# A change to a kernel

A Trainium2 kernel in raw Bass. Each change is traced through the code before it is run; then its result is given, and at the end why.

## The inputs

The reference program's inputs, by name, type and shape:

~~~text
x: float32 [16, 128, 128]
fside_Bx1x1024x16_0: float32 [16, 1, 128, 16]
cond_1024: float32 [16, 128]
L0_cond_W: float32 [128, 128]
L0_cond_fc_bias: float32 [128]
L0_ffn_W1: float32 [512, 128]
L0_ffn_b1: float32 [512]
L0_ffn_W2: float32 [128, 512]
L0_ffn_b2: float32 [128]
L1_cond_Wxz: float32 [128, 128]
L1_cond_bxz: float32 [128]
L1_cond_Whz: float32 [128, 128]
L1_cond_bhz: float32 [128]
L1_cond_Wxr: float32 [128, 128]
L1_cond_bxr: float32 [128]
L1_cond_Whr: float32 [128, 128]
L1_cond_bhr: float32 [128]
L1_cond_Wxh: float32 [128, 128]
L1_cond_bxh: float32 [128]
L1_cond_Whh: float32 [128, 128]
L1_cond_bhh: float32 [128]
L1_cond_Whq: float32 [128, 128]
L1_cond_bhq: float32 [128]
L1_ffn_router_w: float32 [32, 128]
L1_ffn_router_b: float32 [32]
L1_ffn_weights1: float32 [32, 128, 32]
L1_ffn_bias1: float32 [32, 32]
L1_ffn_weights2: float32 [32, 32, 128]
L1_ffn_bias2: float32 [32, 128]
~~~

## The kernel

This version passes the check below. Parts that the changes do not touch are left out, as marked.

~~~python
from contextlib import ExitStack
import numpy as np
import concourse.bass as bass
from concourse import mybir
F32 = mybir.dt.float32
BF16 = mybir.dt.bfloat16
F16 = mybir.dt.float16
U32 = mybir.dt.uint32
ALU = mybir.AluOpType
ACT = mybir.ActivationFunctionType
AX = mybir.AxisListType
B, T, C = 16, 128, 128
R = 16
FF = 4 * C
NF = FF // C
E, HE = 32, 32
NE = E * HE // 128
STEPS = 16
K = T // STEPS
N = STEPS * B
EPS = 1e-5
LOW_RANK_SCALE = 1.0 / (C * R)
OFF = 1e30
V_FC, V_COND, V_B1, V_B2, V_BHQ, V_E1 = 0, 1, 1 + B, 1 + B + NF, 2 + B + NF, 3 + B + NF
NV = V_E1 + NE
WXR, WXZ, WXH, WHR, WHZ, WHH, WHQ = range(7)
GATES = 3
def cols(k, n=N):
    return slice(k * n, (k + 1) * n) if isinstance(k, int) else bass.ds(k * n, n)
def build(nc, xT, vT, early, vectors, ffn, gru, gate_bias, consts, expand, router,
          w1, w2, bias2, outT):
    ctx = ExitStack()
    with ctx:
        def sb(name, shape, dt=F32):
            return ctx.enter_context(nc.sbuf_tensor(name, shape, dt))
        def bank(name):
            return ctx.enter_context(nc.psum_tensor(name, [128, 512], F32))
        def sem(name):
            return ctx.enter_context(nc.semaphore(name))
# ... lines 40 to 42 left out
        vec = sb("vec", [128, NV])
        ffn_sb = sb("ffn_sb", [128, 2, FF])
        gru_sb = sb("gru_sb", [128, 7, C])
        gb_sb = sb("gb_sb", [3, 2, GATES, C])
        const_sb = sb("const_sb", [128, 128 + 96 + 3])
        expand_sb = sb("expand_sb", [E, NE * 128])
        router_sb = sb("router_sb", [128, 2, E])
        w1_sb = sb("w1_sb", [128, NE * 128])
        w2_sb = sb("w2_sb", [128, NE, C])
        b2_sb = sb("b2_sb", [96, C])
        weff = sb("weff", [128, B, C])
# ... lines 54 to 74 left out
        w1_hi = sb("w1_hi", [128, NE * 128], F16)
        w1_lo = sb("w1_lo", [128, NE * 128], F16)
        w2_hi = sb("w2_hi", [128, NE, C], F16)
        w2_lo = sb("w2_lo", [128, NE, C], F16)
        router_hi = sb("router_hi", [128, E], F16)
        router_lo = sb("router_lo", [128, E], F16)
        ident = sb("ident", [128, 128], BF16)
        expand_off = sb("expand_off", [E, NE * 128], BF16)
        b2res = sb("b2res", [96, 2, C])
        b2part = sb("b2part", [96, 3, C], BF16)
        b2pick = sb("b2pick", [96, 2, C], BF16)
        bias2_3 = sb("bias2_3", [96, C], BF16)
        x1 = sb("x1", [128, T * B])
# ... lines 88 to 92 left out
        hist = sb("hist", [128, 2, N])
        y_sb = sb("y_sb", [128, N])
        y_hi = sb("y_hi", [128, N], F16)
        y_lo = sb("y_lo", [128, N], F16)
        lg = sb("lg", [128, 2, E])
        top = sb("top", [128, 2, 8])
        idx = sb("idx", [128, 2, 8], U32)
        pen = sb("pen", [128, 2, 96], BF16)
        penT = sb("penT", [E, N], BF16)
        maskT = sb("maskT", [96, N], BF16)
        res = sb("res", [128, 2, N])
        r_sb = sb("r_sb", [128, 2, B])
        z_sb = sb("z_sb", [128, 2, B])
        cand = sb("cand", [128, 2, B])
        keep = sb("keep", [128, 2, B])
# ... lines 108 to 113 left out
        R_bank = [bank("R0"), bank("R1")]
        ZH_bank = [bank("ZH0"), bank("ZH1")]
        F_bank = [bank("F0"), bank("F1")]
        O_bank = bank("O")
        L_bank = bank("L")
        vv_bank = [F_bank[0], F_bank[1], R_bank[0], R_bank[1]]
        pre_bank = [ZH_bank[0], ZH_bank[1], O_bank, L_bank]
        maskT_ps = L_bank[:, 320:320 + N // 2].bitcast(BF16)
        x_in = [sem(f"x_in{i}") for i in range(4)]
        v_in, early_in, vec_in, ffn_in, gru_in = (sem(n) for n in
            ("v_in", "early_in", "vec_in", "ffn_in", "gru_in"))
        gb_in, const_in, expand_in, router_in, w1_in, w2_in, b2_in = (sem(n) for n in
            ("gb_in", "const_in", "expand_in", "router_in", "w1_in", "w2_in", "b2_in"))
        ones_set = sem("ones_set")
# ... lines 128 to 131 left out
        gb_step, b2_step, ident_made, expand_made = (sem(n) for n in
            ("gb_step", "b2_step", "ident_made", "expand_made"))
# ... lines 134 to 136 left out
        whq_mm, y2_made, logit_mm, logits_made, top_made, idx_made, pen_made = (sem(n) for n in
            ("whq_mm", "y2_made", "logit_mm", "logits_made", "top_made", "idx_made", "pen_made"))
        turn_mm, masks_made, exp_hid_mm, exp_relu, exp_out_mm, res_made, out_sent = (sem(n) for n in
            ("turn_mm", "masks_made", "exp_hid_mm", "exp_relu", "exp_out_mm", "res_made", "out_sent"))
# ... lines 141 to 151 left out
            ("g_hi_made", "g_lo_made", "x1_hi_made", "x1_lo_made"))
        ffn_hi, ffn_lo, exp_hi, exp_lo, y_hi_made, y_lo_made = (sem(n) for n in
            ("ffn_hi", "ffn_lo", "exp_hi", "exp_lo", "y_hi_made", "y_lo_made"))
        block = ctx.enter_context(nc.Block())
        def hist_col(par, t):
            if t < 0:
                par, t = 1 - par, STEPS - 1
            return hist[:, par, t * B:(t + 1) * B]
        @block.sync
        def _(sp):
            sp.dma_start(v_sb[:], vT).then_inc(v_in, 16)
            for i in range(4):
                sp.dma_start(x_sb[:, 4 * i:4 * i + 4, :], xT[:, 4 * i:4 * i + 4, :]).then_inc(x_in[i], 16)
            sp.dma_start(router_sb[:], router).then_inc(router_in, 16)
            sp.dma_start(w2_sb[:], w2).then_inc(w2_in, 16)
            sp.dma_start(b2_sb[:], bias2).then_inc(b2_in, 16)
            def store(f, par):
                sp.wait_ge(res_made, f + 1)
                sp.dma_start(outT[:, cols(f)], res[:, par, :]).then_inc(out_sent, 16)
                sp.wait_ge(out_sent, 16 * f + 16)
            for f in range(K):
                store(f, f % 2)
        @block.gpsimd
        def _(pool):
            pool.dma_start(gb_sb[:], gate_bias).then_inc(gb_in, 16)
            pool.dma_start(const_sb[:], consts).then_inc(const_in, 16)
            nc.gpsimd.memset(ones[:], 1.0).then_inc(ones_set, 1)
            nc.gpsimd.memset(ones3[:], 1.0).then_inc(ones_set, 1)
            def g_low(n):
                pool.wait_ge(g_hi_made, n)
                nc.gpsimd.tensor_tensor(g_lo[:, cols(n)], g[:, cols(n)], g_hi[:, cols(n)],
                                        ALU.subtract).then_inc(g_lo_made, 1)
            def x1_low(n):
                pool.wait_ge(x1_hi_made, n)
                nc.gpsimd.tensor_tensor(x1_lo[:], x1[:, cols(n)], x1_hi[:], ALU.subtract).then_inc(x1_lo_made, 1)
            def ffn_low(n, j):
                pool.wait_ge(ffn_hi, (n - 1) * NF + j + 1)
                nc.gpsimd.tensor_tensor(hid_lo[:, j, :], hid[:, j % 2, :], hid_hi[:, j, :],
                                        ALU.subtract).then_inc(ffn_lo, 1)
            def y_low(q):
                pool.wait_ge(y_hi_made, q + 1)
                nc.gpsimd.tensor_tensor(y_lo[:], y_sb[:], y_hi[:], ALU.subtract).then_inc(y_lo_made, 1)
            def expert_low(q, c):
                pool.wait_ge(exp_hi, q * NE + c + 1)
                nc.gpsimd.tensor_tensor(hid_lo[:, c % 4, :], hid[:, c % 2, :], hid_hi[:, c % 4, :],
                                        ALU.subtract).then_inc(exp_lo, 1)
            pool.wait_ge(gb_in, 16)
            pool.wait_ge(const_in, 16)
            flat = gb_sb[:].rearrange("p s g c -> p s (g c)")
# ... lines 201 to 219 left out
            def chunk(k, first, experts, ffn, more_g):
                if ffn:
                    ffn_low(k + 1, 0)
                if experts:
                    y_low(k - 1)
                if ffn:
                    for j in range(1, NF):
                        ffn_low(k + 1, j)
                    x1_low(k + 1)
                if more_g:
                    g_low(k + 2)
                if first:
                    for hi_made, full, hi, lo in ((w1_hi_made, w1_sb[:], w1_hi[:], w1_lo[:]),
                                                  (w2_hi_made, w2_sb[:], w2_hi[:], w2_lo[:]),
                                                  (router_hi_made, router_sb[:, 0, :], router_hi[:], router_lo[:])):
                        pool.wait_ge(hi_made, 1)
                        nc.gpsimd.tensor_tensor(lo, full, hi, ALU.subtract).then_inc(w_lo_made, 1)
                if experts:
                    for c in range(NE):
                        expert_low(k - 1, c)
            chunk(0, True, False, True, True)
            for k in range(1, K - 1):
                chunk(k, False, True, True, k + 2 < K)
            chunk(K - 1, False, True, False, False)
            y_low(K - 1)
            for c in range(NE):
                expert_low(K - 1, c)
        @block.scalar
        def _(act):
            act.dma_start(wt_sb[:], early).then_inc(early_in, 16)
            act.dma_start(vec[:], vectors).then_inc(vec_in, 16)
            act.dma_start(ffn_sb[:], ffn).then_inc(ffn_in, 16)
            act.dma_start(gru_sb[:], gru).then_inc(gru_in, 16)
            act.dma_start(expand_sb[:], expand).then_inc(expand_in, 16)
            act.dma_start(w1_sb[:], w1).then_inc(w1_in, 16)
            def ffn_hidden_relu(n, j):
                act.wait_ge(ffn_hid_mm, n * NF + j + 1)
                if j >= 2:
                    if isinstance(n, int) and n == 0:
                        act.wait_ge(ffn0_out, j - 1)
                    else:
                        act.wait_ge(ffn_lo, (n - 1) * NF + j - 1)
                nc.scalar.activation(hid[:, j % 2, :], F_bank[j % 2][:, 0:N], ACT.Relu,
                                     bias=vec[:, V_B1 + j:V_B1 + j + 1]).then_inc(ffn_relu, 1)
            def y_evacuate(q):
                act.wait_ge(whq_mm, q + 1)
                nc.scalar.activation(y_sb[:], L_bank[:, 0:N], ACT.Identity,
                                     bias=vec[:, V_BHQ:V_BHQ + 1]).then_inc(y2_made, 1)
            def expert_relu(q, c):
                act.wait_ge(exp_hid_mm, q * NE + c + 1)
                if c >= 2:
                    act.wait_ge(exp_lo, q * NE + c - 1)
                nc.scalar.activation(hid[:, c % 2, :], F_bank[c % 2][:, 0:N], ACT.Relu,
                                     bias=vec[:, V_E1 + c:V_E1 + c + 1]).then_inc(exp_relu, 1)
            for i in range(4):
                act.wait_ge(pre_made, i + 1)
                nc.scalar.activation(g[:].rearrange("p (t b) -> p b t", b=B)[:, 4 * i:4 * i + 4, :],
                                     pre[:, i % 2, :, :], ACT.Gelu).then_inc(g_made, 1)
            for j in range(NF):
                ffn_hidden_relu(0, j)
            def gru_chunk(k, par, experts, ffn):
                for t in range(STEPS):
                    p = t % 2
                    act.wait_ge(r_mm, k * STEPS + t + 1)
                    nc.scalar.activation(r_sb[:, p, :], R_bank[par][:, t * B:(t + 1) * B],
                                         ACT.Sigmoid).then_inc(r_made, 1)
                    act.wait_ge(z_mm, k * STEPS + t + 1)
                    nc.scalar.activation(z_sb[:, p, :], ZH_bank[par][:, t * B:(t + 1) * B],
                                         ACT.Sigmoid).then_inc(z_made, 1)
                    if experts and t == 1:
                        y_evacuate(k - 1)
                    act.wait_ge(cand_mm, k * STEPS + t + 1)
                    nc.scalar.activation(cand[:, p, :], ZH_bank[par][:, N + t * B:N + (t + 1) * B],
                                         ACT.Tanh).then_inc(cand_made, 1)
                    if ffn and t < NF:
                        ffn_hidden_relu(k + 1, t)
                    if experts and 7 <= t < 7 + NE:
                        expert_relu(k - 1, t - 7)
            gru_chunk(0, 0, False, True)
            for k in range(1, K - 1):
                gru_chunk(k, k % 2, True, True)
            gru_chunk(K - 1, (K - 1) % 2, True, False)
            y_evacuate(K - 1)
            for c in range(NE):
                expert_relu(K - 1, c)
        @block.vector
        def _(dve):
            def x1_evacuate(n):
# ... lines 308 to 311 left out
                nc.vector.scalar_tensor_tensor(
# ... lines 313 to 315 left out
                    in1=x_sb[:, :, cols(n, STEPS)].rearrange("p b t -> p t b"),
                    op0=ALU.add, op1=ALU.add).then_inc(x1_made, 1)
            def logits(q):
                dve.wait_ge(logit_mm, q + 1)
                nc.vector.tensor_tensor(
                    lg[:], L_bank[:, N:N + 2 * E].rearrange("p (i e) -> p i e", i=2),
                    router_sb[:, 1:2, :].broadcast_to([128, 2, E]), ALU.add).then_inc(logits_made, 1)
            def best_logit(q):
                dve.wait_ge(logits_made, q + 1)
                for i in range(2):
                    nc.vector.max(top[:, i, :], lg[:, i, :]).then_inc(top_made, 1)
# ... lines 327 to 339 left out
            def finish(f, par):
                dve.wait_ge(exp_out_mm, f * NE + NE)
                if not isinstance(f, int) or f >= 2:
                    dve.wait_ge(out_sent, f * 16 - 16)
                nc.vector.scalar_tensor_tensor(out=res[:, par, :], in0=O_bank[:, 0:N], scalar=0.0,
                                               in1=x1[:, cols(f)], op0=ALU.max,
                                               op1=ALU.add).then_inc(res_made, 1)
            def g_high(n):
                nc.vector.tensor_copy(g_hi[:, cols(n)], g[:, cols(n)]).then_inc(g_hi_made, 1)
            def x1_high(n):
                dve.wait_ge(x1_made, n + 1)
                nc.vector.tensor_copy(x1_hi[:], x1[:, cols(n)]).then_inc(x1_hi_made, 1)
            def ffn_high(n, j):
                dve.wait_ge(ffn_relu, n * NF + j + 1)
                nc.vector.tensor_copy(hid_hi[:, j, :], hid[:, j % 2, :]).then_inc(ffn_hi, 1)
            def y_high(q):
                dve.wait_ge(y2_made, q + 1)
                nc.vector.tensor_copy(y_hi[:], y_sb[:]).then_inc(y_hi_made, 1)
            def expert_high(q, c):
                dve.wait_ge(exp_relu, q * NE + c + 1)
                if c >= 4:
                    dve.wait_ge(exp_out_mm, q * NE + c - 3)
                nc.vector.tensor_copy(hid_hi[:, c % 4, :], hid[:, c % 2, :]).then_inc(exp_hi, 1)
            dve.wait_ge(vec_in, 16)
            nc.vector.tensor_scalar(seq_bias[:], vec[:, V_COND:V_COND + B], vec[:, V_FC:V_FC + 1], None,
                                    ALU.add).then_inc(bias_made, 1)
            h0 = vec[:, V_COND:V_COND + B]
            nc.vector.tensor_copy(hist[:, 1, (STEPS - 1) * B:N], h0).then_inc(h_made, 1)
            nc.vector.tensor_copy(m_p[:, 0, 0, :], h0).then_inc(m_hi, 1)
            dve.wait_ge(m_hi, 1)
            nc.vector.tensor_tensor(m_p[:, 0, 1, :], h0, m_p[:, 0, 0, :], ALU.subtract).then_inc(m_lo, 1)
            def effective_weights(i):
                dve.wait_ge(vv_mm, i + 1)
                nc.vector.scalar_tensor_tensor(
                    out=weff[:, 4 * i:4 * i + 4, :],
                    in0=vv_bank[i][:].rearrange("p (b c) -> p b c", b=4), scalar=LOW_RANK_SCALE,
                    in1=wt_sb[:].rearrange("p (o c) -> p o c", o=1).broadcast_to([128, 4, C]),
                    op0=ALU.mult, op1=ALU.add).then_inc(weff_made, 1)
            def pre_activations(i):
                dve.wait_ge(pre_mm, i + 1)
# ... lines 380 to 419 left out
            dve.wait_ge(gru_in, 16)
            nc.vector.tensor_copy(gru_hi[:], gru_sb[:, 0:WHQ, :]).then_inc(gru_hi_made, 1)
            dve.wait_ge(gru_hi_made, 1)
            nc.vector.tensor_tensor(gru_lo[:], gru_sb[:, 0:WHQ, :], gru_hi[:], ALU.subtract).then_inc(gru_lo_made, 1)
            dve.wait_ge(g_made, 4)
            g_high(1)
            x1_evacuate(0)
            def router_constants(t):
                if t == 1:
                    nc.vector.tensor_copy(ident[:], const_sb[:, 0:128]).then_inc(ident_made, 1)
                if t == 2:
                    dve.wait_ge(expand_in, 16)
                    nc.vector.tensor_scalar(expand_off[:], expand_sb[:], OFF, None, ALU.mult).then_inc(expand_made, 1)
                if t == 3:
                    dve.wait_ge(w1_in, 16)
                    nc.vector.tensor_copy(w1_hi[:], w1_sb[:]).then_inc(w1_hi_made, 1)
                if t == 4:
                    dve.wait_ge(w2_in, 16)
                    nc.vector.tensor_copy(w2_hi[:], w2_sb[:]).then_inc(w2_hi_made, 1)
                if t == 6:
                    nc.vector.tensor_copy(router_hi[:], router_sb[:, 0, :]).then_inc(router_hi_made, 1)
                    dve.wait_ge(b2_in, 16)
                    nc.vector.tensor_copy(b2part[:, 0, :], b2_sb[:]).then_inc(b2_step, 1)
                if t == 7:
                    dve.wait_ge(b2_step, 1)
                    nc.vector.tensor_tensor(b2res[:, 0, :], b2_sb[:], b2part[:, 0, :], ALU.subtract).then_inc(b2_step, 1)
                if t == 8:
                    dve.wait_ge(b2_step, 2)
                    nc.vector.tensor_copy(b2part[:, 1, :], b2res[:, 0, :]).then_inc(b2_step, 1)
                if t == 9:
                    dve.wait_ge(b2_step, 3)
                    nc.vector.tensor_tensor(b2res[:, 1, :], b2res[:, 0, :], b2part[:, 1, :], ALU.subtract).then_inc(b2_step, 1)
                if t == 10:
                    dve.wait_ge(b2_step, 4)
                    nc.vector.tensor_copy(b2part[:, 2, :], b2res[:, 1, :]).then_inc(b2_step, 1)
                if t == 11:
                    dve.wait_ge(b2_step, 5)
                    for i in range(3):
                        rows = slice(32 * i, 32 * i + 32)
                        nc.vector.tensor_copy(bias2_3[rows, :], b2part[rows, i, :]).then_inc(b2_step, 1)
            def gru_chunk(k, par, first, experts, ffn, fin, more_g):
                for t in range(STEPS):
                    p, q = t % 2, (t + 1) % 2
                    h_old, h_new = hist_col(par, t - 1), hist_col(par, t)
                    step = k * STEPS + t
                    dve.wait_ge(h_made, step + 1)
                    dve.wait_ge(r_made, step + 1)
                    nc.vector.tensor_tensor(rh_p[:, p, 0, :], r_sb[:, p, :], h_old, ALU.mult).then_inc(rh_hi, 1)
                    nc.vector.tensor_tensor(rh[:, p, :], r_sb[:, p, :], h_old, ALU.mult).then_inc(rh_full, 1)
                    dve.wait_ge(rh_full, step + 1)
                    nc.vector.tensor_tensor(rh_p[:, p, 1, :], rh[:, p, :], rh_p[:, p, 0, :],
                                            ALU.subtract).then_inc(rh_lo, 1)
                    dve.wait_ge(z_made, step + 1)
                    nc.vector.tensor_tensor(zh_p[:, q, 0, :], z_sb[:, p, :], h_old, ALU.mult).then_inc(zh_hi, 1)
                    nc.vector.tensor_tensor(zh[:, q, :], z_sb[:, p, :], h_old, ALU.mult).then_inc(zh_full, 1)
                    nc.vector.tensor_scalar(keep[:, p, :], z_sb[:, p, :], -1.0, 1.0,
                                            ALU.mult, ALU.add).then_inc(keep_made, 1)
                    dve.wait_ge(zh_full, step + 1)
                    nc.vector.tensor_tensor(zh_p[:, q, 1, :], zh[:, q, :], zh_p[:, q, 0, :],
                                            ALU.subtract).then_inc(zh_lo, 1)
                    dve.wait_ge(keep_made, step + 1)
                    dve.wait_ge(cand_made, step + 1)
                    nc.vector.tensor_tensor(m_p[:, q, 0, :], keep[:, p, :], cand[:, p, :], ALU.mult).then_inc(m_hi, 1)
                    nc.vector.tensor_tensor(m[:, q, :], keep[:, p, :], cand[:, p, :], ALU.mult).then_inc(m_full, 1)
                    dve.wait_ge(m_full, step + 1)
                    nc.vector.tensor_tensor(m_p[:, q, 1, :], m[:, q, :], m_p[:, q, 0, :],
                                            ALU.subtract).then_inc(m_lo, 1)
                    nc.vector.tensor_tensor(h_new, zh[:, q, :], m[:, q, :], ALU.add).then_inc(h_made, 1)
                    if first:
                        router_constants(t)
                    if fin and t == 0:
                        finish(k - 2, par)
                    if ffn and t < NF:
                        ffn_high(k + 1, t)
                    if experts:
                        if t == 1:
                            y_high(k - 1)
                        if t == 3:
                            logits(k - 1)
                            best_logit(k - 1)
                        if t == 4:
                            best_expert(k - 1)
                            penalties(k - 1)
                        if t == 6:
                            masks(k - 1)
                        if 7 <= t < 7 + NE:
                            expert_high(k - 1, t - 7)
                    if ffn and t == 5:
                        x1_evacuate(k + 1)
                        x1_high(k + 1)
                    if more_g and t == 6:
                        g_high(k + 2)
            dve.wait_ge(router_in, 16)
            gru_chunk(0, 0, True, False, True, False, True)
            gru_chunk(1, 1, False, True, True, False, True)
            for k in range(2, K - 1):
                gru_chunk(k, k % 2, False, True, True, True, k + 2 < K)
            gru_chunk(K - 1, (K - 1) % 2, False, True, False, True, False)
            y_high(K - 1)
            finish(K - 2, K % 2)
            logits(K - 1)
            best_logit(K - 1)
            best_expert(K - 1)
            penalties(K - 1)
            masks(K - 1)
            for c in range(NE):
                expert_high(K - 1, c)
            finish(K - 1, (K - 1) % 2)
        @block.tensor
        def _(pe):
            mm = nc.tensor.matmul
            def three(out, w_hi, w_lo, a_hi, a_lo, stop, wait_lo=None, shared=False):
                mm(out, w_lo, a_hi, start=False, stop=False, skip_group_check=shared)
                mm(out, w_hi, a_hi, start=False, stop=False, skip_group_check=shared)
                if wait_lo:
                    pe.wait_ge(*wait_lo)
                return mm(out, w_hi, a_lo, start=False, stop=stop, skip_group_check=shared)
# ... lines 537 to 553 left out
            def project(n, par, gate):
                out = [R_bank[par][:, 0:N], ZH_bank[par][:, 0:N], ZH_bank[par][:, N:2 * N]][gate]
                mm(out, gbias3[:, gate * C:(gate + 1) * C], ones3[:], start=(gate < 2), stop=False,
                   skip_group_check=True)
                if isinstance(n, int) and n == 0:
                    mm(out, gru_sb[:, WXR + gate, :], x1[:, cols(0)], start=False, stop=False,
                       skip_group_check=True)
                    return
                if gate == 0:
                    pe.wait_ge(x1_hi_made, n)
                three(out, gru_hi[:, WXR + gate, :], gru_lo[:, WXR + gate, :], x1_hi[:], x1_lo[:], False,
                      (x1_lo_made, n) if gate == 0 else None, shared=True)
            def whq(q, par):
                mm(L_bank[:, 0:N], gru_sb[:, WHQ, :], hist[:, par, :], start=True, stop=True).then_inc(whq_mm, 1)
            def router_logits(q):
                pe.wait_ge(y_lo_made, q + 1)
                for i in range(2):
# ... lines 571 to 573 left out
                    ins = mm(out, y_hi[:, tok], router_lo[:], start=False, stop=True)
                ins.then_inc(logit_mm, 1)
            def turn_masks(q):
                pe.wait_ge(pen_made, 2 * q + 2)
                for i in range(2):
                    ins = nc.tensor.transpose(maskT_ps[0:96, i * 128:(i + 1) * 128], pen[:, i, :], ident[:])
                ins.then_inc(turn_mm, 1)
            def expert_hidden(q, c):
                if c == 0:
                    pe.wait_ge(masks_made, 2 * q + 2)
                if c >= 2:
                    pe.wait_ge(exp_relu, q * NE + c - 1)
                mm(F_bank[c % 2][:, 0:N], expand_off[:, c * 128:(c + 1) * 128], penT[:], start=True, stop=False)
                block_c = slice(c * 128, (c + 1) * 128)
                three(F_bank[c % 2][:, 0:N], w1_hi[:, block_c], w1_lo[:, block_c], y_hi[:], y_lo[:],
                      True).then_inc(exp_hid_mm, 1)
            def expert_out(q, c):
                if c == 0:
                    mm(O_bank[:, 0:N], bias2_3[:], maskT[:], start=True, stop=False)
                pe.wait_ge(exp_hi, q * NE + c + 1)
                three(O_bank[:, 0:N], w2_hi[:, c, :], w2_lo[:, c, :], hid_hi[:, c % 4, :], hid_lo[:, c % 4, :],
                      c == NE - 1, (exp_lo, q * NE + c + 1)).then_inc(exp_out_mm, 1)
            def product(out, gate, part, low=False):
                if not low:
                    mm(out, gru_lo[:, WHR + gate, :], part, start=False, stop=False, skip_group_check=True)
                return mm(out, gru_hi[:, WHR + gate, :], part, start=False, stop=low, skip_group_check=True)
            def low_rank(i):
                for b in range(4 * i, 4 * i + 4):
                    ins = mm(vv_bank[i][:, (b % 4) * C:(b % 4 + 1) * C], v_sb[:, b, :], v_sb[:, b, :],
                             start=True, stop=True)
                ins.then_inc(vv_mm, 1)
            def pre_product(i):
                pe.wait_ge(weff_made, i + 1)
                pe.wait_ge(x_in[i], 16)
                for b in range(4 * i, 4 * i + 4):
                    ins = mm(pre_bank[i][:, (b % 4) * T:(b % 4 + 1) * T], weff[:, b, :], x_sb[:, b, :],
                             start=True, stop=True)
                ins.then_inc(pre_mm, 1)
            pe.wait_ge(v_in, 16)
            low_rank(0)
# ... lines 614 to 644 left out
                project(0, 0, gate)
            pe.wait_ge(gru_lo_made, 1)
            pe.wait_ge(wq16_made, 1)
            def gru_chunk(k, par, first, experts, ffn, fin):
                for t in range(STEPS):
                    q = t % 2
                    step = k * STEPS + t
                    at = slice(t * B, (t + 1) * B)
                    r_out, z_out = R_bank[par][:, at], ZH_bank[par][:, at]
                    if not (first and t == 0):
                        pe.wait_ge(zh_lo, step)
                        product(r_out, 0, zh_p[:, q, 0, :])
                        product(r_out, 0, zh_p[:, q, 1, :], low=True)
                    pe.wait_ge(m_hi, step + 1)
                    product(r_out, 0, m_p[:, q, 0, :])
                    if not (first and t == 0):
                        product(z_out, 1, zh_p[:, q, 0, :])
                        product(z_out, 1, zh_p[:, q, 1, :], low=True)
                    product(z_out, 1, m_p[:, q, 0, :])
                    pe.wait_ge(m_lo, step + 1)
                    product(r_out, 0, m_p[:, q, 1, :], low=True).then_inc(r_mm, 1)
                    product(z_out, 1, m_p[:, q, 1, :], low=True).then_inc(z_mm, 1)
                    if ffn and t < NF:
                        ffn_hidden(k + 1, t)
                    if experts and t == 3:
                        router_logits(k - 1)
                    if experts and t == 6:
                        turn_masks(k - 1)
                    if experts and 7 <= t < 7 + NE:
                        expert_hidden(k - 1, t - 7)
                    if ffn and t == 15:
                        project(k + 1, 1 - par, 2)
                    pe.wait_ge(z_made, step + 1)
                    pe.wait_ge(rh_hi, step + 1)
                    c_out = ZH_bank[par][:, N + t * B:N + (t + 1) * B]
                    product(c_out, 2, rh_p[:, q, 0, :])
                    pe.wait_ge(rh_lo, step + 1)
                    product(c_out, 2, rh_p[:, q, 1, :], low=True).then_inc(cand_mm, 1)
                    if experts and t == 0:
                        whq(k - 1, 1 - par)
                    if fin and t == 1:
                        pe.wait_ge(res_made, k - 1)
                    if ffn and 1 <= t < 1 + NF:
                        ffn_out(k + 1, t - 1)
                    if ffn and t == 6:
                        project(k + 1, 1 - par, 0)
                    if ffn and t == 7:
                        project(k + 1, 1 - par, 1)
                    if experts and 8 <= t < 8 + NE:
                        expert_out(k - 1, t - 8)
            gru_chunk(0, 0, True, False, True, False)
            for s, n in ((ident_made, 1), (expand_made, 1), (w_lo_made, 3), (b2_step, 8)):
                pe.wait_ge(s, n)
            gru_chunk(1, 1, False, True, True, False)
            for k in range(2, K - 1):
                gru_chunk(k, k % 2, False, True, True, True)
            gru_chunk(K - 1, (K - 1) % 2, False, True, False, True)
            pe.wait_ge(h_made, K * STEPS + 1)
            whq(K - 1, (K - 1) % 2)
            router_logits(K - 1)
            turn_masks(K - 1)
            expert_hidden(K - 1, 0)
            expert_hidden(K - 1, 1)
            pe.wait_ge(res_made, K - 1)
            for c in range(NE):
                expert_out(K - 1, c)
                if c + 2 < NE:
                    expert_hidden(K - 1, c + 2)
def kernel(x, fside_Bx1x1024x16_0, cond_1024, L0_cond_W, L0_cond_fc_bias, L0_ffn_W1, L0_ffn_b1,
           L0_ffn_W2, L0_ffn_b2, L1_cond_Wxz, L1_cond_bxz, L1_cond_Whz, L1_cond_bhz, L1_cond_Wxr,
           L1_cond_bxr, L1_cond_Whr, L1_cond_bhr, L1_cond_Wxh, L1_cond_bxh, L1_cond_Whh, L1_cond_bhh,
# ... lines 716 to 723 left out
    arrays = {
# ... lines 725 to 733 left out
        "consts": np.concatenate([np.eye(128, dtype=f32), np.tile(np.arange(E, dtype=f32), (128, 3)),
                                  np.eye(128, 3, dtype=f32)], 1),
        "expand": np.repeat(np.eye(E, dtype=f32), HE, axis=1),
        "router": np.stack([a(L1_ffn_router_w).T, np.stack([a(L1_ffn_router_b)] * 128)], 1),
        "w1": a(L1_ffn_weights1).transpose(1, 0, 2).reshape(C, E * HE),
        "w2": a(L1_ffn_weights2).reshape(NE, 128, C).transpose(1, 0, 2),
        "bias2": np.concatenate([a(L1_ffn_bias2)] * 3, 0),
    }
    arrays = {n: np.ascontiguousarray(v) for n, v in arrays.items()}
    nc = bacc.Bacc("TRN2", target_bir_lowering=False, num_devices=1)
    args = [nc.dram_tensor(n, v.shape, mybir.dt.from_np(v.dtype), kind="ExternalInput").ap()
            for n, v in arrays.items()]
    out = nc.dram_tensor("outT", (C, T * B), F32, kind="ExternalOutput").ap()
# ... lines 747 to 750 left out
~~~

## The check

Each version is built for the chip and then run in the instruction-level simulator with its race detector on. The run must end, and the outputs must be finite and agree with the reference within bounds. A version can fail by a data race, a semaphore race, a deadlock, NaN or inf, wrong values, a read of memory that it has not written, or a refusal by the build. The simulator fills memory that was never written with NaN and refuses most reads of bytes that still belong to an earlier tile. The race detector takes semaphore waits and drains, with what follows from them, as order. Queue order serves between TensorE's matmuls and transposes, except in the row-tile case below; on another engine it does not order a compute instruction's write after an earlier compute instruction's read, whatever the distance. It also counts as data races, when nothing orders them, two engines on one PSUM bank and 32-partition quadrant, reads included; two matmuls from different row tiles of one tiling mode into one bank and quadrant; and two Pool instructions in which different Q7 cores both read or both write the same 16 partitions, the cores being counted from each operand's start partition. A wait on an engine's compute instruction covers its earlier compute instructions. Most reads of SBUF or PSUM bytes last written under another tensor's name are refused, padding included.

## Change 1, to the kernel above

~~~diff
--- before.py
+++ after.py
@@ -28,7 +28,7 @@
 def cols(k, n=N):
     return slice(k * n, (k + 1) * n) if isinstance(k, int) else bass.ds(k * n, n)
 def build(nc, xT, vT, early, vectors, ffn, gru, gate_bias, consts, expand, router,
-          w1, w2, bias2, outT):
+          w1, w2, bias1, bias2, outT):
     ctx = ExitStack()
     with ctx:
         def sb(name, shape, dt=F32):
@@ -47,6 +47,7 @@
         const_sb = sb("const_sb", [128, 128 + 96 + 3])
         expand_sb = sb("expand_sb", [E, NE * 128])
         router_sb = sb("router_sb", [128, 2, E])
+        b1_sb = sb("b1_sb", [1, NE * 128])
         w1_sb = sb("w1_sb", [128, NE * 128])
         w2_sb = sb("w2_sb", [128, NE, C])
         b2_sb = sb("b2_sb", [96, C])
@@ -79,7 +80,9 @@
         router_hi = sb("router_hi", [128, E], F16)
         router_lo = sb("router_lo", [128, E], F16)
         ident = sb("ident", [128, 128], BF16)
-        expand_off = sb("expand_off", [E, NE * 128], BF16)
+        expand_off = sb("expand_off", [E + 3, NE * 128], BF16)
+        b1res = sb("b1res", [1, 2, NE * 128])
+        b1part = sb("b1part", [1, 3, NE * 128], BF16)
         b2res = sb("b2res", [96, 2, C])
         b2part = sb("b2part", [96, 3, C], BF16)
         b2pick = sb("b2pick", [96, 2, C], BF16)
@@ -101,6 +104,17 @@
         penT = sb("penT", [E, N], BF16)
         maskT = sb("maskT", [96, N], BF16)
         res = sb("res", [128, 2, N])
+        y_last = sb("y_last", [128, 2, 128])
+        y_last_hi = sb("y_last_hi", [128, 2, 128], F16)
+        y_last_lo = sb("y_last_lo", [128, 2, 128], F16)
+        lg_last = sb("lg_last", [128, 2, E])
+        top_last = sb("top_last", [128, 2, 8])
+        idx_last = sb("idx_last", [128, 2, 8], U32)
+        pen_last = sb("pen_last", [128, 2, 96], BF16)
+        penT_last = sb("penT_last", [E + 3, 2, 128], BF16)
+        maskT_last = sb("maskT_last", [96, 2, 128], BF16)
+        hid_last_hi = sb("hid_last_hi", [128, 2, NE, 128], F16)
+        hid_last_lo = sb("hid_last_lo", [128, 2, NE, 128], F16)
         r_sb = sb("r_sb", [128, 2, B])
         z_sb = sb("z_sb", [128, 2, B])
         cand = sb("cand", [128, 2, B])
@@ -119,6 +133,8 @@
         vv_bank = [F_bank[0], F_bank[1], R_bank[0], R_bank[1]]
         pre_bank = [ZH_bank[0], ZH_bank[1], O_bank, L_bank]
         maskT_ps = L_bank[:, 320:320 + N // 2].bitcast(BF16)
+        last_hid_bank = [R_bank[0], ZH_bank[0], F_bank[0], F_bank[1]]
+        last_out_bank = [R_bank[1], ZH_bank[1]]
         x_in = [sem(f"x_in{i}") for i in range(4)]
         v_in, early_in, vec_in, ffn_in, gru_in = (sem(n) for n in
             ("v_in", "early_in", "vec_in", "ffn_in", "gru_in"))
@@ -152,6 +168,11 @@
             ("g_hi_made", "g_lo_made", "x1_hi_made", "x1_lo_made"))
         ffn_hi, ffn_lo, exp_hi, exp_lo, y_hi_made, y_lo_made = (sem(n) for n in
             ("ffn_hi", "ffn_lo", "exp_hi", "exp_lo", "y_hi_made", "y_lo_made"))
+        b1_in, b1_step, b1_rows, b1_ones = (sem(n) for n in ("b1_in", "b1_step", "b1_rows", "b1_ones"))
+        last_y_mm, last_y, last_y_hi, last_y_lo, last_logit_mm, last_logits, last_top, last_idx = (
+            sem("last_" + n) for n in ("y_mm", "y", "y_hi", "y_lo", "logit_mm", "logits", "top", "idx"))
+        last_pen, last_turn_mm, last_masks, last_hid_mm, last_hi, last_lo, last_out_mm, last_res, last_sent = (
+            sem("last_" + n) for n in ("pen", "turn_mm", "masks", "hid_mm", "hi", "lo", "out_mm", "res", "sent"))
         block = ctx.enter_context(nc.Block())
         def hist_col(par, t):
             if t < 0:
@@ -165,12 +186,18 @@
             sp.dma_start(router_sb[:], router).then_inc(router_in, 16)
             sp.dma_start(w2_sb[:], w2).then_inc(w2_in, 16)
             sp.dma_start(b2_sb[:], bias2).then_inc(b2_in, 16)
+            sp.dma_start(b1_sb[:], bias1).then_inc(b1_in, 16)
             def store(f, par):
                 sp.wait_ge(res_made, f + 1)
                 sp.dma_start(outT[:, cols(f)], res[:, par, :]).then_inc(out_sent, 16)
                 sp.wait_ge(out_sent, 16 * f + 16)
-            for f in range(K):
+            for f in range(K - 1):
                 store(f, f % 2)
+            for h in range(2):
+                sp.wait_ge(last_res, h + 1)
+                sp.dma_start(outT[:, (K - 1) * N + h * 128:(K - 1) * N + (h + 1) * 128],
+                             res[:, (K - 1) % 2, h * 128:(h + 1) * 128]).then_inc(last_sent, 16)
+            sp.wait_ge(last_sent, 32)
         @block.gpsimd
         def _(pool):
             pool.dma_start(gb_sb[:], gate_bias).then_inc(gb_in, 16)
@@ -234,6 +261,19 @@
                                                   (router_hi_made, router_sb[:, 0, :], router_hi[:], router_lo[:])):
                         pool.wait_ge(hi_made, 1)
                         nc.gpsimd.tensor_tensor(lo, full, hi, ALU.subtract).then_inc(w_lo_made, 1)
+                    pool.wait_ge(b1_in, 16)
+                    t_s(b1part[:, 0, :], b1_sb[:], 0.0, None, ALU.add).then_inc(b1_step, 1)
+                    pool.wait_ge(b1_step, 1)
+                    t_t(b1res[:, 0, :], b1_sb[:], b1part[:, 0, :], ALU.subtract).then_inc(b1_step, 1)
+                    pool.wait_ge(b1_step, 2)
+                    t_s(b1part[:, 1, :], b1res[:, 0, :], 0.0, None, ALU.add).then_inc(b1_step, 1)
+                    pool.wait_ge(b1_step, 3)
+                    t_t(b1res[:, 1, :], b1res[:, 0, :], b1part[:, 1, :], ALU.subtract).then_inc(b1_step, 1)
+                    pool.wait_ge(b1_step, 4)
+                    t_s(b1part[:, 2, :], b1res[:, 1, :], 0.0, None, ALU.add).then_inc(b1_step, 1)
+                    pool.wait_ge(b1_step, 5)
+                    for i in range(3):
+                        pool.dma_start(expand_off[E + i:E + i + 1, :], b1part[:, i, :]).then_inc(b1_rows, 16)
                 if experts:
                     for c in range(NE):
                         expert_low(k - 1, c)
@@ -241,9 +281,6 @@
             for k in range(1, K - 1):
                 chunk(k, False, True, True, k + 2 < K)
             chunk(K - 1, False, True, False, False)
-            y_low(K - 1)
-            for c in range(NE):
-                expert_low(K - 1, c)
         @block.scalar
         def _(act):
             act.dma_start(wt_sb[:], early).then_inc(early_in, 16)
@@ -271,13 +308,22 @@
                     act.wait_ge(exp_lo, q * NE + c - 1)
                 nc.scalar.activation(hid[:, c % 2, :], F_bank[c % 2][:, 0:N], ACT.Relu,
                                      bias=vec[:, V_E1 + c:V_E1 + c + 1]).then_inc(exp_relu, 1)
+            def last_y_evacuate(h):
+                act.wait_ge(last_y_mm, h + 1)
+                nc.scalar.activation(y_last[:, h, :], L_bank[:, 0:128], ACT.Identity,
+                                     bias=vec[:, V_BHQ:V_BHQ + 1]).then_inc(last_y, 1)
+            def last_relu(h, c):
+                act.wait_ge(last_hid_mm, h * NE + c + 2)
+                nc.scalar.activation(hid_last_hi[:, h, c:c + 2, :],
+                                     last_hid_bank[c // 2][:, 0:256].rearrange("p (c n) -> p c n", c=2),
+                                     ACT.Relu).then_inc(last_hi, 1)
             for i in range(4):
                 act.wait_ge(pre_made, i + 1)
                 nc.scalar.activation(g[:].rearrange("p (t b) -> p b t", b=B)[:, 4 * i:4 * i + 4, :],
                                      pre[:, i % 2, :, :], ACT.Gelu).then_inc(g_made, 1)
             for j in range(NF):
                 ffn_hidden_relu(0, j)
-            def gru_chunk(k, par, experts, ffn):
+            def gru_chunk(k, par, experts, ffn, last=False):
                 for t in range(STEPS):
                     p = t % 2
                     act.wait_ge(r_mm, k * STEPS + t + 1)
@@ -288,6 +334,8 @@
                                          ACT.Sigmoid).then_inc(z_made, 1)
                     if experts and t == 1:
                         y_evacuate(k - 1)
+                    if last and t == 9:
+                        last_y_evacuate(0)
                     act.wait_ge(cand_mm, k * STEPS + t + 1)
                     nc.scalar.activation(cand[:, p, :], ZH_bank[par][:, N + t * B:N + (t + 1) * B],
                                          ACT.Tanh).then_inc(cand_made, 1)
@@ -298,10 +346,13 @@
             gru_chunk(0, 0, False, True)
             for k in range(1, K - 1):
                 gru_chunk(k, k % 2, True, True)
-            gru_chunk(K - 1, (K - 1) % 2, True, False)
-            y_evacuate(K - 1)
-            for c in range(NE):
-                expert_relu(K - 1, c)
+            gru_chunk(K - 1, (K - 1) % 2, True, False, last=True)
+            last_relu(0, 0)
+            last_y_evacuate(1)
+            for c in range(2, NE, 2):
+                last_relu(0, c)
+            for c in range(0, NE, 2):
+                last_relu(1, c)
         @block.vector
         def _(dve):
             def x1_evacuate(n):
@@ -360,6 +411,45 @@
                 if c >= 4:
                     dve.wait_ge(exp_out_mm, q * NE + c - 3)
                 nc.vector.tensor_copy(hid_hi[:, c % 4, :], hid[:, c % 2, :]).then_inc(exp_hi, 1)
+            def last_y_parts(h):
+                dve.wait_ge(last_y, h + 1)
+                nc.vector.tensor_copy(y_last_hi[:, h, :], y_last[:, h, :]).then_inc(last_y_hi, 1)
+                dve.wait_ge(last_y_hi, h + 1)
+                nc.vector.tensor_tensor(y_last_lo[:, h, :], y_last[:, h, :], y_last_hi[:, h, :],
+                                        ALU.subtract).then_inc(last_y_lo, 1)
+            def last_best_logit(h):
+                dve.wait_ge(last_logit_mm, h + 1)
+                nc.vector.tensor_tensor(lg_last[:, h, :], L_bank[:, N:N + E], router_sb[:, 1, :],
+                                        ALU.add).then_inc(last_logits, 1)
+                dve.wait_ge(last_logits, h + 1)
+                nc.vector.max(top_last[:, h, :], lg_last[:, h, :]).then_inc(last_top, 1)
+            def last_best_expert(h):
+                dve.wait_ge(last_top, h + 1)
+                nc.vector.max_index(idx_last[:, h, :], top_last[:, h, :], lg_last[:, h, :]).then_inc(last_idx, 1)
+            def last_penalties(h):
+                dve.wait_ge(last_idx, h + 1)
+                nc.vector.tensor_scalar(pen_last[:, h, :], const_sb[:, 128:224], idx_last[:, h, 0:1], 1.0,
+                                        ALU.is_equal, ALU.subtract).then_inc(last_pen, 1)
+            def make_last_masks(h):
+                dve.wait_ge(last_turn_mm, h + 1)
+                nc.vector.tensor_copy(penT_last[0:E, h, :], maskT_ps[0:E, 0:128]).then_inc(last_masks, 1)
+                nc.vector.tensor_scalar(maskT_last[:, h, :], maskT_ps[0:96, 0:128], 1.0, None,
+                                        ALU.add).then_inc(last_masks, 1)
+            def last_low(h, c):
+                dve.wait_ge(last_hi, (h * NE + c) // 2 + 1)
+                nc.vector.scalar_tensor_tensor(
+                    out=hid_last_lo[:, h, c:c + 2, :],
+                    in0=last_hid_bank[c // 2][:, 0:256].rearrange("p (c n) -> p c n", c=2), scalar=0.0,
+                    in1=hid_last_hi[:, h, c:c + 2, :], op0=ALU.max, op1=ALU.subtract).then_inc(last_lo, 1)
+            def last_finish(h):
+                dve.wait_ge(last_out_mm, h + 1)
+                if h == 0:
+                    dve.wait_ge(out_sent, (K - 1) * 16 - 16)
+                half = slice(h * 128, (h + 1) * 128)
+                nc.vector.scalar_tensor_tensor(
+                    out=res[:, (K - 1) % 2, half], in0=last_out_bank[h][:, 0:128], scalar=0.0,
+                    in1=x1[:, (K - 1) * N + h * 128:(K - 1) * N + (h + 1) * 128],
+                    op0=ALU.max, op1=ALU.add).then_inc(last_res, 1)
             dve.wait_ge(vec_in, 16)
             nc.vector.tensor_scalar(seq_bias[:], vec[:, V_COND:V_COND + B], vec[:, V_FC:V_FC + 1], None,
                                     ALU.add).then_inc(bias_made, 1)
@@ -429,13 +519,15 @@
                     nc.vector.tensor_copy(ident[:], const_sb[:, 0:128]).then_inc(ident_made, 1)
                 if t == 2:
                     dve.wait_ge(expand_in, 16)
-                    nc.vector.tensor_scalar(expand_off[:], expand_sb[:], OFF, None, ALU.mult).then_inc(expand_made, 1)
+                    nc.vector.tensor_scalar(expand_off[0:E, :], expand_sb[:], OFF, None, ALU.mult).then_inc(expand_made, 1)
                 if t == 3:
                     dve.wait_ge(w1_in, 16)
                     nc.vector.tensor_copy(w1_hi[:], w1_sb[:]).then_inc(w1_hi_made, 1)
                 if t == 4:
                     dve.wait_ge(w2_in, 16)
                     nc.vector.tensor_copy(w2_hi[:], w2_sb[:]).then_inc(w2_hi_made, 1)
+                if t == 5:
+                    nc.vector.memset(penT_last[E:E + 3, :, :], 1.0).then_inc(b1_ones, 1)
                 if t == 6:
                     nc.vector.tensor_copy(router_hi[:], router_sb[:, 0, :]).then_inc(router_hi_made, 1)
                     dve.wait_ge(b2_in, 16)
@@ -457,7 +549,7 @@
                     for i in range(3):
                         rows = slice(32 * i, 32 * i + 32)
                         nc.vector.tensor_copy(bias2_3[rows, :], b2part[rows, i, :]).then_inc(b2_step, 1)
-            def gru_chunk(k, par, first, experts, ffn, fin, more_g):
+            def gru_chunk(k, par, first, experts, ffn, fin, more_g, last=False):
                 for t in range(STEPS):
                     p, q = t % 2, (t + 1) % 2
                     h_old, h_new = hist_col(par, t - 1), hist_col(par, t)
@@ -509,22 +601,36 @@
                         x1_high(k + 1)
                     if more_g and t == 6:
                         g_high(k + 2)
+                    if last and t == 9:
+                        last_y_parts(0)
+                    if last and t == 11:
+                        last_best_logit(0)
+                    if last and t == 12:
+                        last_best_expert(0)
+                        last_penalties(0)
+                    if last and t == 14:
+                        make_last_masks(0)
             dve.wait_ge(router_in, 16)
             gru_chunk(0, 0, True, False, True, False, True)
             gru_chunk(1, 1, False, True, True, False, True)
             for k in range(2, K - 1):
                 gru_chunk(k, k % 2, False, True, True, True, k + 2 < K)
-            gru_chunk(K - 1, (K - 1) % 2, False, True, False, True, False)
-            y_high(K - 1)
+            gru_chunk(K - 1, (K - 1) % 2, False, True, False, True, False, last=True)
+            last_low(0, 0)
+            last_y_parts(1)
             finish(K - 2, K % 2)
-            logits(K - 1)
-            best_logit(K - 1)
-            best_expert(K - 1)
-            penalties(K - 1)
-            masks(K - 1)
-            for c in range(NE):
-                expert_high(K - 1, c)
-            finish(K - 1, (K - 1) % 2)
+            last_low(0, 2)
+            last_best_logit(1)
+            last_best_expert(1)
+            last_penalties(1)
+            last_low(0, 4)
+            last_low(0, 6)
+            make_last_masks(1)
+            for c in range(0, NE, 2):
+                last_low(1, c)
+                if c == 2:
+                    last_finish(0)
+            last_finish(1)
         @block.tensor
         def _(pe):
             mm = nc.tensor.matmul
@@ -583,7 +689,7 @@
                     pe.wait_ge(masks_made, 2 * q + 2)
                 if c >= 2:
                     pe.wait_ge(exp_relu, q * NE + c - 1)
-                mm(F_bank[c % 2][:, 0:N], expand_off[:, c * 128:(c + 1) * 128], penT[:], start=True, stop=False)
+                mm(F_bank[c % 2][:, 0:N], expand_off[0:E, c * 128:(c + 1) * 128], penT[:], start=True, stop=False)
                 block_c = slice(c * 128, (c + 1) * 128)
                 three(F_bank[c % 2][:, 0:N], w1_hi[:, block_c], w1_lo[:, block_c], y_hi[:], y_lo[:],
                       True).then_inc(exp_hid_mm, 1)
@@ -593,6 +699,38 @@
                 pe.wait_ge(exp_hi, q * NE + c + 1)
                 three(O_bank[:, 0:N], w2_hi[:, c, :], w2_lo[:, c, :], hid_hi[:, c % 4, :], hid_lo[:, c % 4, :],
                       c == NE - 1, (exp_lo, q * NE + c + 1)).then_inc(exp_out_mm, 1)
+            def last_whq(h):
+                mm(L_bank[:, 0:128], gru_sb[:, WHQ, :], hist[:, (K - 1) % 2, h * 128:(h + 1) * 128],
+                   start=True, stop=True).then_inc(last_y_mm, 1)
+            def last_router_logits(h):
+                pe.wait_ge(last_y_lo, h + 1)
+                out = L_bank[:, N:N + E]
+                mm(out, y_last_lo[:, h, :], router_hi[:], start=True, stop=False)
+                mm(out, y_last_hi[:, h, :], router_hi[:], start=False, stop=False)
+                mm(out, y_last_hi[:, h, :], router_lo[:], start=False, stop=True).then_inc(last_logit_mm, 1)
+            def last_turn_masks(h):
+                pe.wait_ge(last_pen, h + 1)
+                nc.tensor.transpose(maskT_ps[0:96, 0:128], pen_last[:, h, :], ident[:]).then_inc(last_turn_mm, 1)
+            def last_hidden(h, c):
+                if c == 0:
+                    pe.wait_ge(last_masks, 2 * h + 2)
+                if h == 1 and c % 2 == 0:
+                    pe.wait_ge(last_lo, c // 2 + 1)
+                out = last_hid_bank[c // 2][:, (c % 2) * 128:(c % 2 + 1) * 128]
+                block_c = slice(c * 128, (c + 1) * 128)
+                mm(out, expand_off[:, block_c], penT_last[:, h, :], start=True, stop=False)
+                three(out, w1_hi[:, block_c], w1_lo[:, block_c], y_last_hi[:, h, :], y_last_lo[:, h, :],
+                      True).then_inc(last_hid_mm, 1)
+            def last_out(h, c):
+                out = last_out_bank[h][:, 0:128]
+                if c == 0:
+                    mm(out, bias2_3[:], maskT_last[:, h, :], start=True, stop=False)
+                if c % 2 == 0:
+                    pe.wait_ge(last_lo, (h * NE + c) // 2 + 1)
+                ins = three(out, w2_hi[:, c, :], w2_lo[:, c, :], hid_last_hi[:, h, c, :],
+                            hid_last_lo[:, h, c, :], c == NE - 1)
+                if c == NE - 1:
+                    ins.then_inc(last_out_mm, 1)
             def product(out, gate, part, low=False):
                 if not low:
                     mm(out, gru_lo[:, WHR + gate, :], part, start=False, stop=False, skip_group_check=True)
@@ -645,7 +783,7 @@
                 project(0, 0, gate)
             pe.wait_ge(gru_lo_made, 1)
             pe.wait_ge(wq16_made, 1)
-            def gru_chunk(k, par, first, experts, ffn, fin):
+            def gru_chunk(k, par, first, experts, ffn, fin, last=False):
                 for t in range(STEPS):
                     q = t % 2
                     step = k * STEPS + t
@@ -674,6 +812,13 @@
                         expert_hidden(k - 1, t - 7)
                     if ffn and t == 15:
                         project(k + 1, 1 - par, 2)
+                    if last and t == 11:
+                        last_router_logits(0)
+                    if last and t == 14:
+                        last_turn_masks(0)
+                    if last and t == 15:
+                        last_hidden(0, 0)
+                        last_hidden(0, 1)
                     pe.wait_ge(z_made, step + 1)
                     pe.wait_ge(rh_hi, step + 1)
                     c_out = ZH_bank[par][:, N + t * B:N + (t + 1) * B]
@@ -692,24 +837,37 @@
                         project(k + 1, 1 - par, 1)
                     if experts and 8 <= t < 8 + NE:
                         expert_out(k - 1, t - 8)
+                    if last and t == 8:
+                        last_whq(0)
             gru_chunk(0, 0, True, False, True, False)
             for s, n in ((ident_made, 1), (expand_made, 1), (w_lo_made, 3), (b2_step, 8)):
                 pe.wait_ge(s, n)
             gru_chunk(1, 1, False, True, True, False)
             for k in range(2, K - 1):
                 gru_chunk(k, k % 2, False, True, True, True)
-            gru_chunk(K - 1, (K - 1) % 2, False, True, False, True)
+            pe.wait_ge(b1_rows, 48)
+            pe.wait_ge(b1_ones, 1)
+            gru_chunk(K - 1, (K - 1) % 2, False, True, False, True, last=True)
             pe.wait_ge(h_made, K * STEPS + 1)
-            whq(K - 1, (K - 1) % 2)
-            router_logits(K - 1)
-            turn_masks(K - 1)
-            expert_hidden(K - 1, 0)
-            expert_hidden(K - 1, 1)
-            pe.wait_ge(res_made, K - 1)
+            last_whq(1)
+            for c in range(2, 6):
+                last_hidden(0, c)
+            last_router_logits(1)
+            last_hidden(0, 6)
+            last_hidden(0, 7)
+            last_out(0, 0)
+            last_out(0, 1)
+            last_turn_masks(1)
+            for c in range(2, NE):
+                last_out(0, c)
+                if c % 2 == 0:
+                    last_hidden(1, c - 2)
+                    last_hidden(1, c - 1)
             for c in range(NE):
-                expert_out(K - 1, c)
-                if c + 2 < NE:
-                    expert_hidden(K - 1, c + 2)
+                last_out(1, c)
+                if c == 0:
+                    last_hidden(1, 6)
+                    last_hidden(1, 7)
 def kernel(x, fside_Bx1x1024x16_0, cond_1024, L0_cond_W, L0_cond_fc_bias, L0_ffn_W1, L0_ffn_b1,
            L0_ffn_W2, L0_ffn_b2, L1_cond_Wxz, L1_cond_bxz, L1_cond_Whz, L1_cond_bhz, L1_cond_Wxr,
            L1_cond_bxr, L1_cond_Whr, L1_cond_bhr, L1_cond_Wxh, L1_cond_bxh, L1_cond_Whh, L1_cond_bhh,
@@ -737,6 +895,7 @@
         "router": np.stack([a(L1_ffn_router_w).T, np.stack([a(L1_ffn_router_b)] * 128)], 1),
         "w1": a(L1_ffn_weights1).transpose(1, 0, 2).reshape(C, E * HE),
         "w2": a(L1_ffn_weights2).reshape(NE, 128, C).transpose(1, 0, 2),
+        "bias1": a(L1_ffn_bias1).reshape(1, E * HE),
         "bias2": np.concatenate([a(L1_ffn_bias2)] * 3, 0),
     }
     arrays = {n: np.ascontiguousarray(v) for n, v in arrays.items()}
~~~

### Trace

1. The hunks, in order.
 - `build` gains `bias1`; new tensors `b1_sb`, `b1res`, `b1part`; `expand_off` grows to 35 rows.
 - New `*_last` tensors in halves of 128 tokens; aliases `last_hid_bank` (R0, ZH0, F0, F1) and `last_out_bank` (R1, ZH1).
 - 21 new semaphores.
 - SP: load of `b1_sb`; stores 0..6, then two half stores.
 - Pool: three-way split of bias1 and three DMAs into `expand_off` rows 32..34; tail loop removed.
 - ACT: `last_y_evacuate`, `last_relu`; old tail removed.
 - DVE: `last_*` helpers, the memset of `penT_last[32:35]`, calls at t = 9, 11, 12, 14, a new tail.
 - PE: `last_*` helpers, calls at t = 8, 11, 14, 15, `b1_rows`/`b1_ones` waits, a new tail.
 - Host: `"bias1"` between `"w2"` and `"bias2"`.

2. Constants: N=256, K=8, NE=8, STEPS=16. The last chunk is k=7, par=1. The new signature order `w1, w2, bias1, bias2` matches the dictionary order. The call of `build` is left out.

3. Space. Growth is `b1res` 8192, `b1part` 6144, `b1_sb` 4096, two hidden arrays 4096 each, about 3.8 KiB of small ones: near 30 KiB per partition. The printed tensors are mostly 8 KiB or less; the total cannot be formed because lines 54 to 74 are left out. No new PSUM tensor appears.

4. Bias rows. Pool waits `b1_in` 16, then each split step waits the previous `b1_step` (1 to 5); the DMAs start after 5, when all three parts exist. `t_s` and `t_t` are not defined in the printed lines; lines 201 to 219 are left out. The DMAs give `b1_rows` 48 and PE waits 48, the full total, so sharing one semaphore leaves no partial meaning. DVE now writes `expand_off[0:E, :]` only, and the ordinary `expand_hidden` reads `expand_off[0:E, ...]`, so rows 32..34 have one writer and no early reader. The copy is bf16 to bf16, without a cast.

5. `penT_last` rows 32..34 come from `memset(penT_last[E:E + 3, :, :], 1.0)`, starting at partition 32; PE waits `b1_ones` 1. Rows 0..31 come from `make_last_masks`. All 35 rows are thus written before the K=35 matmul. Its value is OFF × (0 or -1) plus the three bias parts, so unselected experts stay hugely negative and Relu gives 0.

6. `last_whq(0)` at the end of t=8 reads `hist[:, 1, 0:128]`, steps 0..7. Is step 7's column complete? PE has just waited `rh_hi` for step 8, and DVE issued that after `dve.wait_ge(h_made, step + 1)`, which covers step 7's write. For h=1, PE waits `h_made` 129 = 1 + 128.

7. L bank before that write: y_evacuate(6) is covered through `y_lo_made`, and the logits and mask reads by `masks_made` 14 in `expert_hidden(6, 0)` at t=7. No DVE or ACT read remains open.

8. L bank in half 0. ACT reads at t=9 after `last_y_mm` 1; DVE splits at the end of t=9; PE's logits at t=11 wait `last_y_lo` 1, which implies the ACT read ended. DVE reads logits at the end of t=11; PE transposes at t=14 after `last_pen` 1; DVE masks at the end of t=14; PE waits `last_masks` 2 at t=15. Each wait names work one trip or more earlier in its producer, or earlier in the same trip before PE's cand product. In particular DVE's t=14 `h_made` is issued before the mask wait, and PE's t=14 transpose is issued before its own cand product, so no cycle appears.

9. L bank in half 1. `last_whq(1)` follows the `last_masks` 2 wait. `last_router_logits(1)` waits `last_y_lo` 2, `last_turn_masks(1)` waits `last_pen` 2, and DVE's mask read follows `last_turn_mm` 2. The Trainium skill's PSUM page says any two engines on one bank and quadrant collide, reads included; these handoffs leave one engine at a time.

10. Hidden banks, half 0. R0 and ZH0 belonged to chunk 6; PE's work in chunk 7 follows the ACT reads through `h_made`-dependent waits. F0 and F1 were last read by `expert_relu(6, 6)` and `(6, 7)`; `expert_out(6, c)` waits `exp_hi`, hence the Relu, for every c by t=15. `last_hidden(0, 4)` comes after that.

11. Could DVE's `last_low` read beside ACT's `last_relu` in one bank? First trip: ACT waits `last_hid_mm` 2, DVE waits `last_hi` 1. Middle (0,4): ACT waits 6, DVE 3. Last (1,6): ACT 16, DVE 8. Rewrites: `last_hidden(1, c)` at even c waits `last_lo` c//2+1, i.e. 1, 2, 3, 4; the odd c shares that bank. The second `start=True` in a bank clears bits only after the first group's stop. Closed both ways.

12. Tail order. ACT: relu(0,0), y(1), relu(0,2..6), relu(1,..). DVE: low(0,0), y parts(1), finish(6), low(0,2), logits to penalties(1), low(0,4), low(0,6), masks(1), low(1,0), low(1,2), finish(0), low(1,4), low(1,6), finish(1). PE supplies hidden 0..5 before `last_y_lo` 2, then hidden 6, 7, then `last_out(0, 0)` needing `last_lo` 1. `last_turn_masks(1)` needs only DVE work before low(0,4). `last_hidden(1, 0)` needs `last_masks` 4, after low(0,6), whose hidden inputs are already issued. `last_out(1, 0)` needs `last_lo` 5, from `last_hid_mm` 10, reached by hidden (1,1). DVE's finish(0) needs `last_out_mm` 1, issued before `last_out(1, 0)`, and PE reaches it with `last_lo` 4. Nothing waits in a circle.

13. Output banks. R1 and ZH1 were last read by ACT for step 127; `h_made` 129 covers both. `last_finish(0)` reads R1 when PE writes only ZH1 and hidden banks; `last_finish(1)` reads ZH1 after `last_out_mm` 2. O bank gets no write after expert_out(6, 7), so removing PE's tail `res_made` wait exposes nothing; finish(6) waits `exp_out_mm` 56.

14. `res`: finish(6) writes par 0 after `out_sent` 80 (stores 0..4). `last_finish(0)` writes par 1 after 96, which includes store 5. The halves are stored after `last_res` 1 and 2, and `last_sent` 32 ends SP.

15. Operands: `scalar_tensor_tensor` takes one PSUM input and one SBUF input; Relu reads PSUM and writes F16 SBUF; Pool touches SBUF only; the 96×128 bf16 transpose has unit step and even runs. The U32 pointer scalar in `last_penalties` is read by VectorE at its own dtype. `last_low` gives max(psum,0) − hi, matching the Relu split. The bodies of `penalties` and `best_expert` are left out.

16. R0, ZH0, R1 and ZH1 earlier held groups built with `skip_group_check=True`; the new groups lack that flag. Their products ended with `stop=low` true, and the new ones each start afresh with `start=True`. On the chip that clears the bits. The group bookkeeping is not shown and carries no verdict.

17. Forecast: no fault was met. The riskiest new access is the PE rewrite of the hidden banks in half 1 while DVE still reads them, closed by `pe.wait_ge(last_lo, c // 2 + 1)`. The version should pass, with some doubt left on unseen definitions and group bookkeeping.

Verdict before the run: it passes the check (chance of passing: 79 in 100).

### Result

The version passed the check.

## Why change 1 passed

A near version failed with a data race:

~~~text
RaceCondition: Serialization hazard (Pool instruction with Q7 core 2 writing SBUF partitions 32-47 then Pool instruction with Q7 core 0 writing SBUF partitions 32-47): the earlier instruction is Pool instruction #7 and engine Pool is only synchronized with Pool instructions through #4 when the current instruction issues; two Q7 cores both reading, or both writing, the same 16 SBUF partitions at the same time can corrupt data and hang the Pool engine (seen on trn2 hardware). Make the Pool engine wait for the earlier instruction's completion before it issues the current one.
Earlier instruction:
[cut]
~~~

From that version to this one:

~~~diff
--- before.py
+++ after.py
@@ -169,5 +169,5 @@
         ffn_hi, ffn_lo, exp_hi, exp_lo, y_hi_made, y_lo_made = (sem(n) for n in
             ("ffn_hi", "ffn_lo", "exp_hi", "exp_lo", "y_hi_made", "y_lo_made"))
-        b1_in, b1_step, b1_rows = sem("b1_in"), sem("b1_step"), sem("b1_rows")
+        b1_in, b1_step, b1_rows, b1_ones = (sem(n) for n in ("b1_in", "b1_step", "b1_rows", "b1_ones"))
         last_y_mm, last_y, last_y_hi, last_y_lo, last_logit_mm, last_logits, last_top, last_idx = (
             sem("last_" + n) for n in ("y_mm", "y", "y_hi", "y_lo", "logit_mm", "logits", "top", "idx"))
@@ -205,5 +205,4 @@
             nc.gpsimd.memset(ones[:], 1.0).then_inc(ones_set, 1)
             nc.gpsimd.memset(ones3[:], 1.0).then_inc(ones_set, 1)
-            nc.gpsimd.memset(penT_last[E:E + 3, :, :], 1.0).then_inc(ones_set, 1)
             def g_low(n):
                 pool.wait_ge(g_hi_made, n)
@@ -528,4 +527,6 @@
                     dve.wait_ge(w2_in, 16)
                     nc.vector.tensor_copy(w2_hi[:], w2_sb[:]).then_inc(w2_hi_made, 1)
+                if t == 5:
+                    nc.vector.memset(penT_last[E:E + 3, :, :], 1.0).then_inc(b1_ones, 1)
                 if t == 6:
                     nc.vector.tensor_copy(router_hi[:], router_sb[:, 0, :]).then_inc(router_hi_made, 1)
@@ -846,4 +847,5 @@
                 gru_chunk(k, k % 2, False, True, True, True)
             pe.wait_ge(b1_rows, 48)
+            pe.wait_ge(b1_ones, 1)
             gru_chunk(K - 1, (K - 1) % 2, False, True, False, True, last=True)
             pe.wait_ge(h_made, K * STEPS + 1)
~~~

The easiest place to break is the constant 1.0 in rows 32 to 34 of `penT_last`, which multiply the three bias rows of `expand_off`. The near version wrote them on Pool, after `nc.gpsimd.memset(ones[:], 1.0)` and the `ones3` memset, with no wait between.

The rule comes from the check and the message: Pool's Q7 cores are counted from each operand's start partition. `penT_last[E:E + 3, :, :]` starts at partition 32, so core 0 writes it. An operand from partition 0 that reaches those rows has core 2 there. The message names core 2, then core 0, both writing partitions 32-47, with Pool synchronized only through #4 while the earlier instruction is #7. Its instruction texts are cut, but the later one is the `penT_last` memset, the only instruction that the repair takes off Pool and one that starts at partition 32; the earlier one is likely the `ones` memset (shape left out).

This version issues `nc.vector.memset(penT_last[E:E + 3, :, :], 1.0).then_inc(b1_ones, 1)`, so Q7 cores take no part in that write. Moving engines makes the order to PE explicit: `pe.wait_ge(b1_ones, 1)` stands before the last GRU chunk, whose t = 15 holds the first read. The new printed Pool arithmetic uses one-row tensors from partition 0; rows 32 to 34 of `expand_off` are filled by DMA.

On a chip. No chip run of this version is shown, and a pass in the simulator leaves that open.

The trace in hindsight. The deciding step is 5: it names the memset at partition 32 and PE's wait on `b1_ones` 1, which orders the write before the matmul. It does not say why the memset stands on VectorE. Step 4 follows the new Pool instructions' semaphores, and step 15 says "Pool touches SBUF only"; neither counts Q7 cores from the operands' starts, so the near version's fault went untested.



Step 4 rested on the left-out definitions of `t_s` and `t_t`, and step 3 could not total the space. The pass settles both for this check, as well as the group bookkeeping doubt of step 16.

To carry over. When a change adds a Pool instruction whose operand starts at a partition other than 0, count the Q7 cores from that start and check for a wait or an explicit drain after earlier Pool instructions in which another core accesses the same 16 partitions in the same direction, both writing or both reading.
